# A change to a kernel

A Trainium2 kernel in raw Bass. Each change is traced through the code before it is run; then its result is given, and at the end why.

## The inputs

The reference program's inputs, by name, type and shape:

~~~text
L0_attn_x: float32 [4, 2048, 256]
L0_attn_sin: float32 [1369, 16]
L0_attn_cos: float32 [1369, 16]
L0_attn_w_qkv: float32 [256, 768]
L0_attn_b_qkv: float32 [768]
L0_attn_w_proj: float32 [256, 256]
L0_attn_b_proj: float32 [256]
L0_ffn_w_gate: float32 [704, 256]
L0_ffn_w_up: float32 [704, 256]
L0_ffn_w_down: float32 [256, 704]
~~~

## The kernel

This version passes the check below. Parts that the changes do not touch are left out, as marked.

~~~python
from contextlib import ExitStack
import concourse.bass as bass
from concourse import mybir
F32 = mybir.dt.float32
BF16 = mybir.dt.bfloat16
I32 = mybir.dt.int32
ALU = mybir.AluOpType
ACT = mybir.ActivationFunctionType
AX = mybir.AxisListType
P = 128
B, N, C = 4, 2048, 256
H, DH = 16, 16
HALF = DH // 2
G = B * H
ROPE = 1369
PRE = N - ROPE
FF = 704
FH = FF // 2
BLK = 16
CT = C // P
CHUNK = 512
CHUNKS = N // CHUNK
NCH = B * CHUNKS
KT = N // P
TILES = B * KT
SCALE = 0.25
EPS = 1e-5
PARTS = 3
STACK = 6 * DH
ROWS = STACK + PARTS
UNROLL = 4
FK = [(0, 128), (128, 128), (256, FH - 256)]
BELOW = 1.0 + 2.0 ** -22
# ... lines 34 to 41 stand in the diff
    def __init__(self, eng, i):
        self.eng, self.i, self.products = eng, i, {}
    def __mul__(self, k):
        if k not in self.products:
            self.products[k] = self.eng.snap(self.i * k)
        return self.products[k]
class At:
    def __init__(self, i, c):
        self.i, self.c, self.u = i, c, c % UNROLL
    def times(self, k, plus=0):
        return self.i * (UNROLL * k) + (self.c * k + plus)
    def back(self, steps):
        return At(self.i, self.c - steps)
    def static(self, c):
        return isinstance(self.i, int) and self.c == c
    def quad(self, k, plus=0):
        return self.i * k + (self.c // UNROLL * k + plus)
def wait_after(eng, sem, value):
    if not isinstance(value, int) or value > 0:
        eng.wait_ge(sem, value)
def run_steps(eng, total, stages):
    longest = max(lag for lag, _ in stages)
    first = -(-(longest + UNROLL) // UNROLL) * UNROLL
    last = total // UNROLL * UNROLL
    def straight(s):
        for lag, fn in stages:
            if 0 <= s - lag < total:
                fn(At(0, s - lag))
    if last - first < UNROLL:
        first = last = total + longest
    for s in range(first):
        straight(s)
    if last > first:
        with eng.Fori(0, (last - first) // UNROLL) as register:
            i = Turn(eng, register)
            for u in range(UNROLL):
                for lag, fn in stages:
# ... lines 79 to 91 stand in the diff
    with ctx:
        def sb(name, shape, dt=F32):
            return ctx.enter_context(nc.sbuf_tensor(name, shape, dt))
# ... lines 95 to 101 stand in the diff
        v_all = sb("v_all", [P, B * H * KT * DH])
        wgT = sb("wgT", [P, CT, FF])
        wuT = sb("wuT", [P, CT, FF])
        wdT = sb("wdT", [P, 6, C])
        wp = sb("wp", [P, CT, C])
        bp_bc = sb("bp_bc", [P, C])
# ... lines 108 to 111 left out
        def carve():
            at = [0]
            def take(words, pattern=None, dt=F32, **dims):
                a = arena[:, at[0]:at[0] + words]
                at[0] += words
                assert at[0] <= arena_words
                if dt != F32:
                    a = a.bitcast(dt)
                return a.rearrange(pattern, **dims) if pattern else a
            return take
        take = carve()
# ... lines 123 to 131 left out
        bqk = take(4)
        bv_bc = take(C)
        WB = (6 * C + 6 * C + 2 * FF) // BLK
        take = carve()
        w_nat = take(WB * BLK)
        w_xn = take(WB * BLK)
        w_m = take(WB * BLK)
        w_am, w_sc, w_inv = take(WB), take(WB), take(WB)
        take = carve()
        qs = [take(N // 2, dt=BF16) for _ in range(4)]
        ks = [take(N // 2, dt=BF16) for _ in range(4)]
        pt = [take(N) for _ in range(2)]
        vs = [take(KT * 32, "p (t d) -> p t d", t=KT) for _ in range(2)]
        ost = [take(CHUNK) for _ in range(2)]
        mx = [take(KT * CHUNKS, "p (q c) -> p q c", c=CHUNKS) for _ in range(2)]
# ... lines 147 to 153 stand in the diff
        y_r = [take(C) for _ in range(4)]
        x1_r = [take(C) for _ in range(4)]
        xh_r = [take(C) for _ in range(4)]
        xm_r = [take(C) for _ in range(2)]
        xhT_r = [take(C, "p (c t) -> p c t", c=CT) for _ in range(2)]
        y2_r = [take(C) for _ in range(4)]
# ... lines 160 to 163 left out
        sum1, sum2, var1, var2 = (take(4) for _ in range(4))
        x_am, x_sc, x_inv = ([take(C // BLK) for _ in range(2)] for _ in range(3))
        h_am, h_sc, h_inv = ([take(FF // BLK) for _ in range(2)] for _ in range(3))
        hh_r = [v_all[:, i * FF:(i + 1) * FF] for i in range(4)]
        hm_r = [v_all[:, (4 + i) * FF:(5 + i) * FF] for i in range(2)]
        e_r = [v_all[:, (6 + i) * FF:(7 + i) * FF] for i in range(2)]
# ... lines 170 to 178 stand in the diff
        qk_psum, qk_out, v_psum, v_out = (sem(n) for n in ("qk_psum", "qk_out", "v_psum", "v_out"))
        rot_ready, rotsin, t1_done, qr_done, p1_done, r1_done, p2_done, parts_ready = (sem(n) for n in (
# ... lines 181 to 192 stand in the diff
        y2_done, y2_step, std2_done, ln2_step, o_done = (sem(n) for n in ("y2_done", "y2_step", "std2_done", "ln2_step", "o_done"))
        wg_n = w_nat[:, 0:6 * C].rearrange("p (r c) -> p r c", c=C)
        wu_n = w_nat[:, 6 * C:12 * C].rearrange("p (r c) -> p r c", c=C)
        wd_n = w_nat[:, 12 * C:].rearrange("p (r f) -> p r f", f=FF)
        LEFT = FF - 5 * P
        block = ctx.enter_context(nc.Block())
        @block.sync
        def _(sp):
            for dst, src in ((wg_n, w_gate), (wu_n, w_up)):
                sp.dma_start(dst[:, 0:5, :], src[0:5 * P, :].rearrange("(r p) c -> p r c", p=P)).then_inc(wffn_in, 16)
# ... lines 203 to 216 left out
            def load_x(n):
                wait_after(sp, v_psum, n.times(2, -2))
                sp.dma_start(xt[n.u % 2], xT.rearrange("(c p) t -> p c t", p=P)[:, :, bass.ds(n.times(CHUNK), CHUNK)]
                             ).then_inc(xt_in[n.u % 2], 16)
            def store_parts(n):
                sp.wait_ge(parts_ready, n.times(1, 1))
                for j in range(PARTS):
                    dst = qk_dram[n.quad(1)].rearrange("m j s h d t -> j (s h d) m t")
                    sp.dma_start(dst[j, :, :, n.u * CHUNK:(n.u + 1) * CHUNK], part[n.u % 2][:, j]
                                 ).then_inc(parts_out[n.u % 2], 16)
# ... lines 227 to 260 stand in the diff
            with sp.Fori(1, B) as b:
                with sp.Fori(0, KT // 4) as q:
                    for c in range(4):
                        load_tile(b, q, c)
        @block.tensor
        def _(pe):
# ... lines 267 to 269 left out
            for nat in (wg_n, wu_n):
                for ct in range(CT):
                    for r0, nr in ((0, 4), (4, 2)):
                        wait_after(pe, wt_out, n - 3)
                        for r in range(r0, r0 + nr):
                            rows = min(P, FF - r * P)
                            mm = nc.tensor.transpose(ps[:, n % 4, (r - r0) * P:(r - r0) * P + rows],
# ... lines 277 to 289 left out
            def project(n):
                p = n.u % 2
                pe.wait_ge(xt_in[p], n.quad(32, 16 * (n.u // 2 + 1)))
                for m in range(4):
                    wait_after(pe, qk_out, n.times(4, m - 3))
                    for c in range(CT):
                        mm = nc.tensor.matmul(ps[:, m, :], wqk[:, c, m * P:(m + 1) * P], xt[p][:, c],
                                              start=(c == 0), stop=(c == CT - 1))
                    mm.then_inc(qk_psum, 1)
                for v in range(2):
                    wait_after(pe, v_out, n.times(2, v - 1))
                    for t in range(2):
                        for c in range(CT):
                            mm = nc.tensor.matmul(ps[:, 4 + v, t * C:(t + 1) * C],
                                                  xt[p][:, c, (2 * v + t) * P:(2 * v + t + 1) * P], wv[:, c],
                                                  start=(c == 0), stop=(c == CT - 1))
                    mm.then_inc(v_psum, 1)
            run_steps(pe, NCH, [(0, project)])
            pe.wait_ge(b_const, 2)
# ... lines 309 to 327 stand in the diff
            def t_tile(g, kb, qb):
# ... lines 329 to 375 stand in the diff
            pe.wait_ge(s_done, G * TILES_S)
            def proj(n):
                pe.wait_ge(att_n, n.times(1, 1))
                wait_after(pe, y_done, n.times(1))
                for ct in range(CT):
                    mm = nc.tensor.matmul(ps[:, 0, 0:C], at_r[n.u][:, ct], wp[:, ct], start=(ct == 0), stop=(ct == CT - 1))
                mm.then_inc(proj_psum, 1)
            def xT_tile(n):
                pe.wait_ge(xh_done, n.times(1, 1))
                wait_after(pe, hT_out, n.times(2, -4))
                for ct in range(CT):
                    mm = nc.tensor.transpose(ps[:, 1, ct * P:(ct + 1) * P], xh_r[n.u][:, ct * P:(ct + 1) * P], ident[:, :])
                mm.then_inc(xhT_psum, 1)
            def gate_up(n):
                pe.wait_ge(xhT_out, n.times(1, 1))
                for hf in range(2):
                    wait_after(pe, h_done, n.times(2, hf - 1))
                    for ct in range(CT):
                        for w, bank in ((wgT, 2 + 2 * hf), (wuT, 3 + 2 * hf)):
                            mm = nc.tensor.matmul(ps[:, bank, 0:FH], xhT_r[n.u % 2][:, ct], w[:, ct, hf * FH:(hf + 1) * FH],
# ... lines 396 to 417 left out
        def _(act):
# ... lines 419 to 425 left out
            for hf in range(2):
                for r in range(CT):
# ... lines 428 to 431 left out
                    nc.scalar.activation(wdT[0:nf, 3 * hf + 2, r * P:(r + 1) * P], ps[0:nf, n % 4, 2 * P:3 * P],
                                         ACT.Copy).then_inc(wt_out, 1)
                    n += 1
            act.wait_ge(wa_in, 64)
            act.wait_ge(prep, 4)
            act.wait_ge(wt_out, 12)
            def qk_out_of_psum(n):
                p = n.u % 2
                wait_after(act, t1_done, n.times(1, -1))
# ... lines 441 to 447 stand in the diff
                    nc.scalar.activation(rot[p][a:a + 64], q_f[p][b:b + 64], ACT.Copy).then_inc(rot_ready, 1)
            run_steps(act, NCH, [(0, qk_out_of_psum)])
# ... lines 450 to 495 stand in the diff
                nc.scalar.activation(x1_r[n.u], y_r[n.u], ACT.Identity, bias=shift1[:, n.u:n.u + 1],
                                     scale=rstd1[:, n.u:n.u + 1]).then_inc(x1_done, 1)
            def norm2(n):
                act.wait_ge(ln2_step, n.quad(LN_STEPS, LN_STEPS))
                wait_after(act, out_st[n.u], n.quad(16))
                nc.scalar.activation(o_r[n.u], y2_r[n.u], ACT.Identity, bias=shift2[:, n.u:n.u + 1],
                                     scale=rstd2[:, n.u:n.u + 1]).then_inc(o_done, 1)
# ... lines 503 to 505 left out
            def xT_out(n):
                act.wait_ge(xhT_psum, n.times(1, 1))
                wait_after(act, gu_psum, n.times(2, -2))
                nc.scalar.activation(xhT_r[n.u % 2], ps[:, 1, 0:C].rearrange("p (c t) -> p c t", c=CT),
                                     ACT.Copy).then_inc(xhT_out, 1)
            def hT_out_of_psum(n):
                wait_after(act, dn_psum, n.times(1, -1))
                for hf, bank in enumerate((6, 1)):
                    act.wait_ge(hT_psum, n.times(2, hf + 1))
                    nf = FK[2][1]
                    nc.scalar.activation(hT_r[n.u % 2][:, 3 * hf:3 * hf + 2], ps[:, bank, 0:2 * P]
# ... lines 517 to 560 stand in the diff
            nc.vector.tensor_tensor(w_nat.rearrange("p (b e) -> p b e", e=BLK), w_xn.rearrange("p (b e) -> p b e", e=BLK),
                                    w_sc.unsqueeze(2).broadcast_to([P, WB, BLK]), ALU.mult).then_inc(w_quant, 1)
            nc.vector.memset(cos_t[:, 0:PRE], 1.0).then_inc(prep, 1)
            nc.vector.memset(sin_t[:, 0:PRE], 0.0).then_inc(prep, 1)
# ... lines 565 to 571 stand in the diff
            def times_cos(n):
                p = n.u % 2
                dve.wait_ge(qk_out, n.times(4, 4))
                wait_after(dve, parts_ready, n.times(1, -1))
                nc.vector.tensor_tensor(rop[p], q_f[p], cos_t[:, n.u * CHUNK:(n.u + 1) * CHUNK].unsqueeze(1)
                                        .broadcast_to([P, 4, CHUNK]), ALU.mult).then_inc(t1_done, 1)
# ... lines 578 to 591 left out
            def v_out_of_psum(n):
                for v in range(2):
# ... lines 594 to 596 left out
                    dst = v_all[:, bass.ds(base, H * KT * DH)].rearrange("p (h t d) -> p t h d", h=H, t=KT)
                    nc.vector.tensor_tensor(dst[:, k0:k0 + 2], ps[:, 4 + v, :].rearrange("p (t h d) -> p t h d", t=2, h=H),
                                            bv_bc.rearrange("p (h d) -> p h d", h=H).unsqueeze(1)
                                            .broadcast_to([P, 2, H, DH]), ALU.add).then_inc(v_out, 1)
            run_steps(dve, NCH, [(2, other_parts), (0, times_cos), (0, v_out_of_psum), (1, rope_and_first_part)])
            def maxima(g):
# ... lines 603 to 622 stand in the diff
                if n.u != 3:
                    return
                at = lambda k: n.quad(VAR_STEPS, k)
                dve.wait_ge(in_bn, n.times(1, 1))
                nc.vector.tensor_tensor(ln_d, bn[:, :, 1], bn[:, :, 4], ALU.subtract).then_inc(step, 1)
                nc.vector.tensor_tensor(var, bn[:, :, 2], bn[:, :, 5], ALU.add).then_inc(step, 1)
                nc.vector.tensor_tensor(sums, bn[:, :, 1], bn[:, :, 4], ALU.add).then_inc(step, 1)
                dve.wait_ge(step, at(3))
                nc.vector.tensor_tensor(ln_d, ln_d, ln_d, ALU.mult).then_inc(step, 1)
# ... lines 632 to 635 left out
            def inverse_std(n, sums, var, sd, r, shift, done, step, used):
                if n.u != 3:
                    return
                at = lambda k: n.quad(LN_STEPS, k)
                def link(k, ins):
                    ins.then_inc(step, 1)
                    dve.wait_ge(step, at(k))
                dve.wait_ge(done, n.quad(1, 1))
                wait_after(dve, used, n.times(1, -3))
                link(1, nc.vector.reciprocal(sd, sd))
                link(2, nc.vector.tensor_tensor(ln_t, sd, sd, ALU.mult))
                link(3, nc.vector.tensor_tensor(ln_t, ln_t, var, ALU.mult))
                link(4, nc.vector.tensor_scalar(ln_t, ln_t, -0.5, 1.5, ALU.mult, ALU.add))
# ... lines 649 to 657 stand in the diff
                wait_after(dve, x1_done, n.times(1, -3))
                nc.vector.tensor_tensor(y_r[n.u], ps[:, 0, 0:C], xr_r[n.u], ALU.add).then_inc(y_done, 1)
                dve.wait_ge(y_done, n.times(1, 1))
                nc.vector.bn_stats(bn1[:, n.u], y_r[n.u]).then_inc(y_step, 1)
                variance(n, bn1, sum1, var1, y_step, var1_step)
            def residual2(n):
                dve.wait_ge(dn_psum, n.times(1, 1))
                wait_after(dve, o_done, n.times(1, -3))
                nc.vector.tensor_tensor(y2_r[n.u], ps[:, 7, 0:C], x1_r[n.u], ALU.add).then_inc(y2_done, 1)
# ... lines 667 to 703 stand in the diff
            nc.gpsimd.memset(wu_n[LEFT:P, 5, :], 0.0).then_inc(w_pad, 1)
            pool.wait_ge(prep, 4)
            def times_sin(n):
                p = n.u % 2
                pool.wait_ge(rot_ready, n.times(2, 2))
                nc.gpsimd.tensor_tensor(rot[p], rot[p], sin_t[:, n.u * CHUNK:(n.u + 1) * CHUNK].unsqueeze(1)
                                        .broadcast_to([P, 4, CHUNK]), ALU.mult).then_inc(rotsin, 1)
# ... lines 711 to 718 left out
            for s in range(4):
                mm = nc.gpsimd.memset(ks[s][96:99, :], 1.0)
# ... lines 721 to 723 left out
            for p in range(2):
                nc.gpsimd.memset(vs[p][:, :, DH + 1:], 0.0)
                mm = nc.gpsimd.memset(vs[p][:, :, DH:DH + 1], 1.0)
# ... lines 727 to 732 left out
            def split_maxima(g):
                for r in range(CHUNKS):
                    at = lambda k: g.times(3 * CHUNKS, 3 * r + k)
                    p, q = g.u % 2, slice(4 * r, 4 * r + 4)
                    pool.wait_ge(neg_max, g.times(CHUNKS, r + 1))
                    nc.gpsimd.tensor_tensor(mp[p][:, q, 0], nm[p][:, q], ones[:, :], ALU.mult).then_inc(m_step, 1)
                    pool.wait_ge(m_step, at(1))
                    nc.gpsimd.tensor_tensor(res[p][:, q], nm[p][:, q], mp[p][:, q, 0], ALU.subtract).then_inc(m_step, 1)
                    pool.wait_ge(m_step, at(2))
                    nc.gpsimd.tensor_tensor(mp[p][:, q, 1], res[p][:, q], ones[:, :], ALU.mult).then_inc(m_step, 1)
                    pool.wait_ge(m_step, at(3))
# ... lines 744 to 760 stand in the diff
                v = t.rearrange("p (b e) -> p b e", e=BLK)
                nc.gpsimd.tensor_tensor(t, t, m, ALU.subtract).then_inc(step, 1)
                pool.wait_ge(step, at)
                nc.gpsimd.tensor_tensor(v, v, sc.unsqueeze(2).broadcast_to([P, blocks, BLK]), ALU.mult).then_inc(done, 1)
            def round_x(n):
                pool.wait_ge(xq_step, n.times(8, 8))
                rounded(xh_r[n.u], xm_r[n.u % 2], x_sc[n.u % 2], xr_step, n.times(1, 1), xh_done, C // BLK)
            def round_h(n):
# ... lines 769 to 775 stand in the diff
def kernel(**inputs):
    import numpy as np
    import concourse.bacc as bacc
    from concourse.bass_utils import run_bass_kernel_spmd
    a = {k.removeprefix("L0_"): np.asarray(v) for k, v in inputs.items()}
# ... lines 781 to 787 stand in the diff
        "sinT": a["attn_sin"].T,
        "cosT": a["attn_cos"].T,
        "w_qk": halves_first(w[:, 0:2 * C]),
        "w_v": w[:, 2 * C:],
        "b_qk": halves_first(b[None, 0:2 * C]).reshape(4, P).T,
        "b_v": b[2 * C:],
# ... lines 794 to 808 left out
~~~

## The check

Each version is built for the chip and then run in the instruction-level simulator with its race detector on. The run must end, and the outputs must be finite and agree with the reference within bounds. A version can fail by a data race, a semaphore race, a deadlock, NaN or inf, wrong values, a read of memory that it has not written, or a refusal by the build. The simulator fills memory that was never written with NaN and refuses most reads of bytes that still belong to an earlier tile. The race detector takes semaphore waits and drains, with what follows from them, as order. Queue order serves between TensorE's matmuls and transposes, except in the row-tile case below; on another engine it does not order a compute instruction's write after an earlier compute instruction's read, whatever the distance. It also counts as data races, when nothing orders them, two engines on one PSUM bank and 32-partition quadrant, reads included; two matmuls from different row tiles of one tiling mode into one bank and quadrant; and two Pool instructions in which different Q7 cores both read or both write the same 16 partitions, the cores being counted from each operand's start partition. A wait on an engine's compute instruction covers its earlier compute instructions. Most reads of SBUF or PSUM bytes last written under another tensor's name are refused, padding included.

## Change 1, to the kernel above

~~~diff
--- before.py
+++ after.py
@@ -34,8 +34,15 @@
 ROUND = 1.5 * 2.0 ** 22
 EXPONENT = 0x7F800000
 TILES_S = KT * CHUNKS
-S_BANKS, T_BANKS = 3, 3
-M_AFTER = (5, 9, 13)
+S_BANKS, T_BANKS, O_BANK = 4, 3, 7
+AHEAD = 4
+RING = []
+for _i in range(TILES_S):
+    RING.append(("s", _i, 0))
+    if _i == AHEAD - 1:
+        RING.append(("m", CHUNKS - 1, -1))
+    elif _i % 16 == AHEAD - 1:
+        RING.append(("m", _i // 16 - 1, 0))
 VAR_STEPS = 6
 LN_STEPS = 6
 class Turn:
@@ -79,13 +86,25 @@
                     fn(At(i, first + u - lag))
         for s in range(last, total + longest):
             straight(s)
-def bank_of(i, banks):
-    return i % banks if i < TILES_S - 1 else 1
-def before_in_bank(i, banks):
+def ring_place(kind, i):
+    return next(q for q, (k, j, _) in enumerate(RING) if (k, j) == (kind, i))
+def t_bank(i):
+    return S_BANKS + (i % T_BANKS if i < TILES_S - 1 else 1)
+def before_in_bank(i):
     d = 1
-    while bank_of((i - d) % TILES_S, banks) != bank_of(i, banks):
+    while t_bank((i - d) % TILES_S) != t_bank(i):
         d += 1
     return d
+def each_head(eng, first, fn):
+    turns = (G - first) // UNROLL
+    for g in range(first):
+        fn(At(0, g))
+    with eng.Fori(0, turns) as register:
+        i = Turn(eng, register)
+        for j in range(UNROLL):
+            fn(At(i, first + j))
+    for g in range(first + turns * UNROLL, G):
+        fn(At(0, g))
 def layer_kernel(nc, x, xT, sinT, cosT, w_qk, w_v, b_qk, b_v, w_proj, b_proj, w_gate, w_up, w_down, eye, out):
     nc.disable_value_cache = True
     ctx = ExitStack()
@@ -95,7 +114,9 @@
         def sem(name):
             return ctx.enter_context(nc.semaphore(name))
         qk_dram = nc.dram_tensor("qk_parts", (B, 4, PARTS, 2, 8, HALF, N), BF16, kind="Internal").ap()
+        qk_heads = qk_dram.rearrange("b (m k) j s h d t -> (b m) k j s h d t", k=2)
         att_dram = nc.dram_tensor("att", (G, DH + 1, N), F32, kind="Internal").ap()
+        inv_dram = nc.dram_tensor("inverse_sums", (G, N), F32, kind="Internal").ap()
         ps = ctx.enter_context(nc.psum_tensor("ps", [P, 8, 512], F32))
         ident = sb("ident", [P, P])
         ident16 = sb("ident16", [P, P], BF16)
@@ -147,7 +168,7 @@
         nm = [take(KT) for _ in range(2)]
         res = [take(KT) for _ in range(2)]
         mp = [take(KT * 2, "p (q j) -> p q j", dt=BF16, q=KT) for _ in range(2)]
-        take = carve()
+        sum_t = [take(KT) for _ in range(4)]
         at_r = [take(CT * P, "p (c t) -> p c t", c=CT) for _ in range(4)]
         sm_r = [take(CT * P, "p (c t) -> p c t", c=CT) for _ in range(4)]
         xr_r = [take(C) for _ in range(4)]
@@ -170,9 +191,11 @@
         ident_in, wffn_in, wa_in, tab_in, wp_in = (sem(n) for n in ("ident_in", "wffn_in", "wa_in", "tab_in", "wp_in"))
         xt_in = [sem(f"xt_in{i}") for i in range(2)]
         slot_in = [sem(f"slot_in{i}") for i in range(4)]
+        sum_in = [sem(f"sum_in{i}") for i in range(4)]
         c_in = [sem(f"c_in{i}") for i in range(4)]
         parts_out = [sem(f"parts_out{i}") for i in range(2)]
         o_store = [sem(f"o_store{i}") for i in range(2)]
+        inv_out = [sem(f"inv_out{i}") for i in range(4)]
         out_st = [sem(f"out_st{i}") for i in range(4)]
         w_pad, filled, w_step, w_quant, prep = (sem(n) for n in ("w_pad", "filled", "w_step", "w_quant", "prep"))
         wt_psum, wt_out, b_const = sem("wt_psum"), sem("wt_out"), sem("b_const")
@@ -181,12 +204,12 @@
             "rot_ready", "rotsin", "t1_done", "qr_done", "p1_done", "r1_done", "p2_done", "parts_ready"))
         s_psum, s_done, neg_max, m_step, m_split = (sem(n) for n in ("s_psum", "s_done", "neg_max", "m_step", "m_split"))
         mt_psum, mt_out, t_psum, p_ready = (sem(n) for n in ("mt_psum", "mt_out", "t_psum", "p_ready"))
-        pv_step, v_staged, o_out = (sem(n) for n in ("pv_step", "v_staged", "o_out"))
-        recip, att_n, xb_done, proj_psum, y_done, y_step = (sem(n) for n in (
-            "recip", "att_n", "xb_done", "proj_psum", "y_done", "y_step"))
+        pv_step, v_staged, o_out, inverted = (sem(n) for n in ("pv_step", "v_staged", "o_out", "inverted"))
+        att_n, xb_done, proj_psum, y_done, y_step = (sem(n) for n in (
+            "att_n", "xb_done", "proj_psum", "y_done", "y_step"))
         std1_done, ln1_step, x1_done = sem("std1_done"), sem("ln1_step"), sem("x1_done")
         xq_step, xr_step, xh_done, xhT_psum, xhT_out = (sem(n) for n in ("xq_step", "xr_step", "xh_done", "xhT_psum", "xhT_out"))
-        gu_psum, e_done, e1_done, si_step, h_done = (sem(n) for n in ("gu_psum", "e_done", "e1_done", "si_step", "h_done"))
+        gu_psum, e_done, h_done = (sem(n) for n in ("gu_psum", "e_done", "h_done"))
         hq_step, hr_step, hq_done, hT_psum, hT_out, dn_psum = (sem(n) for n in (
             "hq_step", "hr_step", "hq_done", "hT_psum", "hT_out", "dn_psum"))
         var1_step, var2_step = sem("var1_step"), sem("var2_step")
@@ -227,34 +250,63 @@
             run_steps(sp, NCH, [(0, load_x), (3, store_parts)])
             for p in range(2):
                 sp.wait_ge(parts_out[p], 16 * PARTS * NCH // 2)
-            def load_stacks(b, m, wait_from=0):
-                for h8 in range(8):
-                    slot = h8 % 4
-                    if h8 >= wait_from:
-                        sp.wait_ge(t_psum, b * (H * TILES_S) + (8 * m + h8 - 3) * TILES_S)
-                    for i, j in enumerate((0, 0, 0, 1, 1, 2)):
-                        sp.dma_start(qs[slot][DH * i:DH * i + DH, :], qk_dram[b, m, j, :, h8]).then_inc(slot_in[slot], 16)
-                    for i, n in ((0, 3), (3, 2), (5, 1)):
-                        sp.dma_start(ks[slot][DH * i:DH * i + DH * n, :], qk_dram[b, 2 + m, 0:n, :, h8]
-                                     ).then_inc(slot_in[slot], 16)
-            load_stacks(0, 0, wait_from=4)
-            load_stacks(0, 1)
-            with sp.Fori(1, B) as b:
-                load_stacks(b, 0)
-                load_stacks(b, 1)
-            for p in range(2):
-                sp.wait_ge(o_store[p], 16 * CHUNKS * (G // 2 + 1))
+            def load_stack(bm, h8):
+                slot = h8 % 4
+                for i, j in enumerate((0, 0, 0, 1, 1, 2)):
+                    sp.dma_start(qs[slot][DH * i:DH * i + DH, :], qk_heads[bm, 0, j, :, h8]).then_inc(slot_in[slot], 16)
+                for i, n in ((0, 3), (3, 2), (5, 1)):
+                    sp.dma_start(ks[slot][DH * i:DH * i + DH * n, :], qk_heads[bm, 1, 0:n, :, h8]
+                                 ).then_inc(slot_in[slot], 16)
+            def head(bm, c):
+                g = bm * 8 + c if isinstance(bm, int) else G // 2
+                g1, g2, g3, bm4 = (k if isinstance(bm, int) else sp.snap(k) for k in (
+                    bm * 8 + (c - 1), bm * 8 + (c - 2), bm * 8 + (c - 3), bm + (c + 4) // 8))
+                if 1 <= g <= G:
+                    sp.wait_ge(o_out, bm * 8 + c)
+                    for qb in range(CHUNKS):
+                        sp.dma_start(att_dram[g1, :, qb * CHUNK:(qb + 1) * CHUNK],
+                                     ost[(c - 1) % 2][32 * qb:32 * qb + DH + 1, :]).then_inc(o_store[(c - 1) % 2], 16)
+                if 2 <= g <= G + 1:
+                    if g >= 6:
+                        sp.wait_ge(inv_out[(c - 2) % 4], bm * 32 + 16 * ((c - 6) // 4 + 1))
+                    sp.wait_ge(o_store[c % 2], bm * (64 * CHUNKS) + 16 * CHUNKS * ((c - 2) // 2 + 2))
+                    sp.dma_start(sum_t[(c - 2) % 4], att_dram[g2, DH, :].rearrange("(p t) -> p t", p=P)
+                                 ).then_inc(sum_in[(c - 2) % 4], 16)
+                if g >= 3:
+                    sp.wait_ge(inverted, bm * 8 + (c - 2))
+                    sp.dma_start(inv_dram[g3].rearrange("(p t) -> p t", p=P), sum_t[(c - 3) % 4]
+                                 ).then_inc(inv_out[(c - 3) % 4], 16)
+                if g < G - 4:
+                    sp.wait_ge(t_psum, bm * (8 * TILES_S) + (c + 1) * TILES_S)
+                    load_stack(bm4, (c + 4) % 8)
+            for h8 in range(4):
+                load_stack(0, h8)
+            for c in range(8):
+                head(0, c)
+            with sp.Fori(1, G // 8 - 1) as bm:
+                for c in range(8):
+                    head(bm, c)
+            for c in range(8):
+                head(G // 8 - 1, c)
             att_v = att_dram.rearrange("(b g) r t -> b g r t", b=B)
+            inv_v = inv_dram.rearrange("(b g) t -> b g t", b=B)
             def load_tile(b, q, c):
                 if not isinstance(q, int):
                     sp.wait_ge(y_done, b * KT + q * 4 + (c - 3))
                 for ct in range(CT):
-                    src = att_v[b, ct * 8:ct * 8 + 8, :, bass.ds(q * (4 * P) + c * P, P)]
-                    sp.dma_start(at_r[c][:, ct], src[:, 0:DH]).then_inc(c_in[c], 16)
-                    sp.dma_start(sm_r[c][:, ct], src[:, DH:DH + 1].broadcast_to([8, DH, P])).then_inc(c_in[c], 16)
+                    heads, tokens = slice(ct * 8, ct * 8 + 8), bass.ds(q * (4 * P) + c * P, P)
+                    sp.dma_start(at_r[c][:, ct], att_v[b, heads, 0:DH, tokens]).then_inc(c_in[c], 16)
+                    sp.dma_start(sm_r[c][:, ct], inv_v[b, heads, tokens].unsqueeze(1).broadcast_to([8, DH, P])
+                                 ).then_inc(c_in[c], 16)
                 sp.dma_start(xr_r[c], x[bass.ds(b * N + q * (4 * P) + c * P, P), :]).then_inc(c_in[c], 16)
             for c in range(4):
                 load_tile(0, 0, c)
+            for c in range(3):
+                head(G // 8, c)
+            for p in range(2):
+                sp.wait_ge(o_store[p], 16 * CHUNKS * (G // 2 + 1))
+            for p in range(4):
+                sp.wait_ge(inv_out[p], 16 * G // 4)
             with sp.Fori(1, KT // 4) as q:
                 for c in range(4):
                     load_tile(0, q, c)
@@ -309,19 +361,32 @@
             pe.wait_ge(prep, 5)
             pe.wait_ge(qk_out, 4 * NCH)
             pe.wait_ge(v_out, 2 * NCH)
+            def ring_free(g, q):
+                back = q - S_BANKS
+                if g.static(0) and back >= 0 and RING[back][2] < 0:
+                    back -= S_BANKS
+                if g.static(0) and back < 0:
+                    return
+                kind, i, head_off = RING[back]
+                h = g.back((1 if back < 0 else 0) - head_off)
+                if kind == "s":
+                    pe.wait_ge(s_done, h.times(TILES_S, i + 1))
+                else:
+                    pe.wait_ge(mt_out, h.times(CHUNKS, i + 1))
             def s_tile(g, i):
                 if i == 0:
                     pe.wait_ge(slot_in[g.u], g.quad(144, 144))
-                wait_after(pe, s_done, g.times(TILES_S, i - before_in_bank(i, S_BANKS) + 1))
+                q = ring_place("s", i)
+                ring_free(g, q)
                 qt, kc = i // CHUNKS, i % CHUNKS
-                nc.tensor.matmul(ps[:, bank_of(i, S_BANKS), :], qs[g.u][0:STACK, qt * P:(qt + 1) * P],
+                nc.tensor.matmul(ps[:, q % S_BANKS, :], qs[g.u][0:STACK, qt * P:(qt + 1) * P],
                                  ks[g.u][0:STACK, kc * CHUNK:(kc + 1) * CHUNK],
                                  start=True, stop=True).then_inc(s_psum, 1)
             def m_tile(g, r):
                 pe.wait_ge(m_split, g.times(CHUNKS, r + 1))
-                wait_after(pe, mt_out, g.times(CHUNKS, r))
-                wait_after(pe, o_out, g.times(1, -1))
-                bank = ps[96:99, 6 + g.u % 2, :].bitcast(BF16)
+                q = ring_place("m", r)
+                ring_free(g.back(RING[q][2]), q)
+                bank = ps[96:99, q % S_BANKS, :].bitcast(BF16)
                 for t in range(4):
                     mm = nc.tensor.transpose(bank[:, t * P:(t + 1) * P], mp[g.u % 2][:, 4 * r + t, 0:PARTS], ident16[:, :])
                 mm.then_inc(mt_psum, 1)
@@ -329,47 +394,45 @@
                 i = kb * CHUNKS + qb
                 if kb == 0:
                     pe.wait_ge(mt_out, g.times(CHUNKS, qb + 1))
-                wait_after(pe, p_ready, g.times(TILES_S, i - before_in_bank(i, T_BANKS) + 1))
-                nc.tensor.matmul(ps[:, S_BANKS + bank_of(i, T_BANKS), :], ks[g.u][0:ROWS, kb * P:(kb + 1) * P],
+                wait_after(pe, p_ready, g.times(TILES_S, i - before_in_bank(i) + 1))
+                nc.tensor.matmul(ps[:, t_bank(i), :], ks[g.u][0:ROWS, kb * P:(kb + 1) * P],
                                  qs[g.u][0:ROWS, qb * CHUNK:(qb + 1) * CHUNK],
                                  start=True, stop=True).then_inc(t_psum, 1)
             def pv(g, kb):
                 if kb == 0:
                     pe.wait_ge(v_staged, g.times(1, 1))
+                    wait_after(pe, o_out, g.times(1))
                 pe.wait_ge(p_ready, g.times(TILES_S, CHUNKS * (kb + 1)))
                 for qb in range(CHUNKS):
-                    mm = nc.tensor.matmul(ps[32 * qb:32 * qb + 32, 6 + g.u % 2, :], vs[g.u % 2][:, kb, :],
+                    mm = nc.tensor.matmul(ps[32 * qb:32 * qb + 32, O_BANK, :], vs[g.u % 2][:, kb, :],
                                           pt[kb % 2][:, qb * CHUNK:(qb + 1) * CHUNK],
                                           start=(kb == 0), stop=(kb == KT - 1))
                 mm.then_inc(pv_step, 1)
             def head(g):
-                nxt, made, last = g.back(-1), 0, g.static(G - 1)
+                nxt, after = g.back(-1), g.back(-2)
                 for kb in range(KT):
-                    due = 0 if last else min(TILES_S, (kb + 1) * TILES_S // (KT - 1))
                     for qb in range(CHUNKS):
                         t_tile(g, kb, qb)
-                        for _ in range((due - made) // (CHUNKS - qb)):
-                            s_tile(nxt, made)
-                            made += 1
-                    if kb in M_AFTER and not last:
-                        m_tile(nxt, M_AFTER.index(kb))
+                        i = kb * CHUNKS + qb + AHEAD
+                        if i < TILES_S and not g.static(G - 1):
+                            s_tile(nxt, i)
+                        elif i >= TILES_S and not g.static(G - 1) and not g.static(G - 2):
+                            s_tile(after, i - TILES_S)
+                    if kb % 4 == 3 and not g.static(G - 1):
+                        m_tile(nxt, kb // 4)
                     if kb:
                         pv(g, kb - 1)
                     elif not g.static(0):
                         pv(g.back(1), KT - 1)
-                if not last:
-                    m_tile(nxt, CHUNKS - 1)
-            for i in range(TILES_S):
-                s_tile(At(0, 0), i)
-            for r in range(CHUNKS):
-                m_tile(At(0, 0), r)
-            head(At(0, 0))
-            with pe.Fori(0, G // 4 - 1) as register:
-                i = Turn(pe, register)
-                for j in range(4):
-                    head(At(i, 1 + j))
-            for g in range(G - 3, G):
-                head(At(0, g))
+            for kind, i, head_off in RING:
+                if kind == "s":
+                    s_tile(At(0, 0), i)
+                elif not head_off:
+                    m_tile(At(0, 0), i)
+            for i in range(AHEAD):
+                s_tile(At(0, 1), i)
+            m_tile(At(0, 0), CHUNKS - 1)
+            each_head(pe, 1, head)
             pv(At(0, G - 1), KT - 1)
             pe.wait_ge(wp_in, 32)
             pe.wait_ge(o_out, G)
@@ -441,7 +504,7 @@
                 for m in range(4):
                     act.wait_ge(qk_psum, n.times(4, m + 1))
                     nc.scalar.activation(q_f[p][:, m], ps[:, m, :], ACT.Identity, bias=bqk[:, m:m + 1],
-                                         scale=SCALE if m < 2 else 1.0).then_inc(qk_out, 1)
+                                         scale=1.0 if m % 2 else SCALE).then_inc(qk_out, 1)
                 act.wait_ge(qk_out, n.times(4, 4))
                 wait_after(act, qr_done, n.times(1, -1))
                 for a, b in ((0, 64), (64, 0)):
@@ -450,46 +513,30 @@
             act.sem_inc(o_store[0], 16 * CHUNKS)
             act.sem_inc(o_store[1], 16 * CHUNKS)
             def maxima(g, r):
+                bank = ring_place("m", r) % S_BANKS
                 act.wait_ge(mt_psum, g.times(CHUNKS, r + 1))
                 nc.scalar.activation(qs[g.u][96:99, r * CHUNK:(r + 1) * CHUNK],
-                                     ps[96:99, 6 + g.u % 2, :].bitcast(BF16)[:, 0:CHUNK], ACT.Copy).then_inc(mt_out, 1)
+                                     ps[96:99, bank, :].bitcast(BF16)[:, 0:CHUNK], ACT.Copy).then_inc(mt_out, 1)
             def out_of_psum(g):
                 act.wait_ge(pv_step, g.times(KT, KT))
                 act.wait_ge(o_store[g.u % 2], g.quad(32 * CHUNKS, 16 * CHUNKS * (g.u // 2 + 1)))
-                nc.scalar.activation(ost[g.u % 2], ps[:, 6 + g.u % 2, :], ACT.Copy).then_inc(o_out, 1)
-            def store(g):
-                act.wait_ge(o_out, g.times(1, 1))
-                for qb in range(CHUNKS):
-                    act.dma_start(att_dram[g.times(1), :, qb * CHUNK:(qb + 1) * CHUNK],
-                                  ost[g.u % 2][32 * qb:32 * qb + DH + 1, :]).then_inc(o_store[g.u % 2], 16)
+                nc.scalar.activation(ost[g.u % 2], ps[:, O_BANK, :], ACT.Copy).then_inc(o_out, 1)
             def head(g):
-                nxt, last = g.back(-1), g.static(G - 1)
                 for kb in range(KT):
                     wait_after(act, pv_step, g.times(KT, kb - 1))
                     for qb in range(CHUNKS):
                         i = kb * CHUNKS + qb
                         act.wait_ge(t_psum, g.times(TILES_S, i + 1))
                         nc.scalar.activation(pt[kb % 2][:, qb * CHUNK:(qb + 1) * CHUNK],
-                                             ps[:, S_BANKS + bank_of(i, T_BANKS), :], ACT.Exp).then_inc(p_ready, 1)
+                                             ps[:, t_bank(i), :], ACT.Exp).then_inc(p_ready, 1)
                         if not g.static(0) and kb == 1 and qb == 0:
                             out_of_psum(g.back(1))
-                    if not g.static(0) and kb == 1:
-                        store(g.back(1))
-                    if kb in M_AFTER and not last:
-                        maxima(nxt, M_AFTER.index(kb))
-                if not last:
-                    maxima(nxt, CHUNKS - 1)
+                    if kb % 4 == 3 and not g.static(G - 1):
+                        maxima(g.back(-1), kb // 4)
             for r in range(CHUNKS):
                 maxima(At(0, 0), r)
-            head(At(0, 0))
-            with act.Fori(0, G // 4 - 1) as register:
-                i = Turn(act, register)
-                for j in range(4):
-                    head(At(i, 1 + j))
-            for g in range(G - 3, G):
-                head(At(0, g))
+            each_head(act, 1, head)
             out_of_psum(At(0, G - 1))
-            store(At(0, G - 1))
             def norm1(n):
                 act.wait_ge(ln1_step, n.quad(LN_STEPS, LN_STEPS))
                 wait_after(act, y2_done, n.times(1, -3))
@@ -517,44 +564,53 @@
                                          .rearrange("p (k t) -> p k t", k=2), ACT.Copy)
                     nc.scalar.activation(hT_r[n.u % 2][0:nf, 3 * hf + 2], ps[0:nf, bank, 2 * P:3 * P],
                                          ACT.Copy).then_inc(hT_out, 1)
-            def one_plus_exp(n):
+            def silu(n):
+                wait_after(act, h_done, n.times(2, -2))
                 for hf in range(2):
-                    e = e_r[n.u % 2][:, hf * FH:(hf + 1) * FH]
                     act.wait_ge(gu_psum, n.times(2, hf + 1))
-                    nc.scalar.activation(e, ps[:, 2 + 2 * hf, 0:FH], ACT.Exp, scale=-1.0).then_inc(e_done, 1)
-                    act.wait_ge(e_done, n.times(2, hf + 1))
-                    nc.scalar.activation(e, e, ACT.Identity, bias=1.0).then_inc(e1_done, 1)
+                    nc.scalar.activation(e_r[n.u % 2][:, hf * FH:(hf + 1) * FH], ps[:, 2 + 2 * hf, 0:FH], ACT.Silu
+                                         ).then_inc(e_done, 1)
             def std(n, step, var, sd, done):
                 if n.u == 3:
                     act.wait_ge(step, n.quad(VAR_STEPS, VAR_STEPS))
                     nc.scalar.activation(sd, var, ACT.Sqrt).then_inc(done, 1)
             run_steps(act, TILES, [
-                (14, norm2), (6, norm1), (7, xT_out), (9, hT_out_of_psum), (7, one_plus_exp),
+                (14, norm2), (6, norm1), (7, xT_out), (9, hT_out_of_psum), (7, silu),
                 (2, lambda n: std(n, var1_step, var1, std1, std1_done)),
                 (10, lambda n: std(n, var2_step, var2, std2, std2_done)), (14, store_out)])
             for c in range(4):
                 act.wait_ge(out_st[c], 16 * TILES // 4)
         @block.vector
         def _(dve):
-            def quantise(x, xn, m, am, sc, inv, step, at, blocks):
-                def link(k, ins):
-                    ins.then_inc(step, 1)
-                    dve.wait_ge(step, at(k))
+            def quantise(jobs):
                 def v(a):
                     return a.rearrange("p (b e) -> p b e", e=BLK)
-                def bc(a):
+                def bc(a, blocks):
                     return a.unsqueeze(2).broadcast_to([P, blocks, BLK])
-                link(1, nc.vector.tensor_reduce(am, v(x), AX.X, ALU.max, apply_absolute_value=True))
-                nc.vector.tensor_scalar(sc, am, 1.0 / 6.0, 1e-12, ALU.mult, ALU.max).then_inc(step, 1)
-                link(3, nc.vector.tensor_scalar(inv, am, BELOW / 6.0, 1e-12 * BELOW, ALU.mult, ALU.max))
-                link(4, nc.vector.reciprocal(inv, inv))
-                link(5, nc.vector.tensor_tensor(v(xn), v(x), bc(inv), ALU.mult))
-                link(6, nc.vector.tensor_scalar(m.bitcast(I32), xn.bitcast(I32), EXPONENT, None, ALU.bitwise_and))
-                link(7, nc.vector.tensor_scalar(m, m, 1.0, ROUND, ALU.max, ALU.mult))
-                return nc.vector.tensor_tensor(xn, xn, m, ALU.add)
+                for k in range(1, 9):
+                    for x, xn, m, am, sc, inv, step, at, blocks in jobs:
+                        if k > 1:
+                            dve.wait_ge(step, at({3: 1, 4: 2}.get(k, k - 1)))
+                        if k == 1:
+                            ins = nc.vector.tensor_reduce(am, v(x), AX.X, ALU.max, apply_absolute_value=True)
+                        elif k == 2:
+                            ins = nc.vector.tensor_scalar(inv, am, BELOW / 6.0, 1e-12 * BELOW, ALU.mult, ALU.max)
+                        elif k == 3:
+                            ins = nc.vector.tensor_scalar(sc, am, 1.0 / 6.0, 1e-12, ALU.mult, ALU.max)
+                        elif k == 4:
+                            ins = nc.vector.reciprocal(inv, inv)
+                        elif k == 5:
+                            ins = nc.vector.tensor_tensor(v(xn), v(x), bc(inv, blocks), ALU.mult)
+                        elif k == 6:
+                            ins = nc.vector.tensor_scalar(m.bitcast(I32), xn.bitcast(I32), EXPONENT, None, ALU.bitwise_and)
+                        elif k == 7:
+                            ins = nc.vector.tensor_scalar(m, m, 1.0, ROUND, ALU.max, ALU.mult)
+                        else:
+                            ins = nc.vector.tensor_tensor(xn, xn, m, ALU.add)
+                        ins.then_inc(step, 1)
             dve.wait_ge(w_pad, 1)
             dve.wait_ge(wffn_in, 80)
-            quantise(w_nat, w_xn, w_m, w_am, w_sc, w_inv, w_step, lambda k: k, WB).then_inc(w_step, 1)
+            quantise([(w_nat, w_xn, w_m, w_am, w_sc, w_inv, w_step, lambda k: k, WB)])
             dve.wait_ge(w_step, 8)
             nc.vector.tensor_tensor(w_xn, w_xn, w_m, ALU.subtract).then_inc(w_quant, 1)
             dve.wait_ge(w_quant, 1)
@@ -565,7 +621,7 @@
             dve.wait_ge(tab_in, 64)
             nc.vector.tensor_scalar(sin_t[0:64, PRE:N], sin_t[0:64, PRE:N], -1.0, None, ALU.mult).then_inc(prep, 1)
             dve.wait_ge(wa_in, 64)
-            nc.vector.tensor_scalar(bqk[:, 0:2], bqk[:, 0:2], SCALE, None, ALU.mult).then_inc(prep, 1)
+            nc.vector.tensor_scalar(bqk[:, 0:4:2], bqk[:, 0:4:2], SCALE, None, ALU.mult).then_inc(prep, 1)
             dve.wait_ge(ident_in, 16)
             nc.vector.tensor_copy(ident16[:, :], ident[:, :]).then_inc(prep, 1)
             dve.wait_ge(prep, 5)
@@ -603,20 +659,21 @@
                 for i in range(TILES_S):
                     qt, kc = i // CHUNKS, i % CHUNKS
                     dve.wait_ge(s_psum, g.times(TILES_S, i + 1))
-                    nc.vector.tensor_reduce(mx[g.u % 2][:, qt, kc:kc + 1], ps[:, bank_of(i, S_BANKS), :], AX.X,
+                    nc.vector.tensor_reduce(mx[g.u % 2][:, qt, kc:kc + 1], ps[:, ring_place("s", i) % S_BANKS, :], AX.X,
                                             ALU.max).then_inc(s_done, 1)
                     if i % 16 == 15:
                         dve.wait_ge(s_done, g.times(TILES_S, i + 1))
                         r = i // 16
                         nc.vector.tensor_reduce(nm[g.u % 2][:, 4 * r:4 * r + 4], mx[g.u % 2][:, 4 * r:4 * r + 4], AX.X,
                                                 ALU.max, negate=True).then_inc(neg_max, 1)
-            maxima(At(0, 0))
-            with dve.Fori(0, G // 4 - 1) as register:
-                i = Turn(dve, register)
-                for j in range(4):
-                    maxima(At(i, 1 + j))
+                    if i == 47 and not (isinstance(g.i, int) and g.c < 3):
+                        invert_sums(g.back(3))
+            def invert_sums(g):
+                dve.wait_ge(sum_in[g.u], g.quad(16, 16))
+                nc.vector.reciprocal(sum_t[g.u], sum_t[g.u]).then_inc(inverted, 1)
+            each_head(dve, 3, maxima)
             for g in range(G - 3, G):
-                maxima(At(0, g))
+                invert_sums(At(0, g))
             dve.wait_ge(pv_step, G * KT)
             dve.wait_ge(o_out, G)
             def variance(n, bn, sums, var, in_bn, step):
@@ -649,9 +706,6 @@
                 link(5, nc.vector.tensor_tensor(r, sd, ln_t, ALU.mult))
                 nc.vector.scalar_tensor_tensor(out=shift, in0=sums, scalar=-0.5, in1=r,
                                                op0=ALU.mult, op1=ALU.mult).then_inc(step, 1)
-            def sum_inverse(n):
-                dve.wait_ge(c_in[n.u], n.quad(80, 80))
-                nc.vector.reciprocal(sm_r[n.u], sm_r[n.u]).then_inc(recip, 1)
             def residual1(n):
                 dve.wait_ge(proj_psum, n.times(1, 1))
                 dve.wait_ge(xb_done, n.times(1, 1))
@@ -667,37 +721,33 @@
                 dve.wait_ge(y2_done, n.times(1, 1))
                 nc.vector.bn_stats(bn2[:, n.u], y2_r[n.u]).then_inc(y2_step, 1)
                 variance(n, bn2, sum2, var2, y2_step, var2_step)
-            def quantise_x(n):
+            def job_x(n):
                 p = n.u % 2
                 dve.wait_ge(x1_done, n.times(1, 1))
                 wait_after(dve, xhT_psum, n.times(1, -3))
                 wait_after(dve, xh_done, n.times(1, -1))
-                quantise(x1_r[n.u], xh_r[n.u], xm_r[p], x_am[p], x_sc[p], x_inv[p], xq_step,
-                         lambda k: n.times(8, k), C // BLK).then_inc(xq_step, 1)
-            def quantise_h(n):
+                return (x1_r[n.u], xh_r[n.u], xm_r[p], x_am[p], x_sc[p], x_inv[p], xq_step, lambda k: n.times(8, k), C // BLK)
+            def job_h(n):
                 p = n.u % 2
-                nb = FH // BLK
                 wait_after(dve, hq_done, n.times(2, -2))
-                for hf in range(2):
-                    cols, blks = slice(hf * FH, (hf + 1) * FH), slice(hf * nb, (hf + 1) * nb)
-                    dve.wait_ge(h_done, n.times(2, hf + 1))
-                    quantise(hh_r[n.u][:, cols], hh_r[n.u][:, cols], hm_r[p][:, cols], h_am[p][:, blks], h_sc[p][:, blks],
-                             h_inv[p][:, blks], hq_step, lambda k: n.times(16, 8 * hf + k), nb).then_inc(hq_step, 1)
+                dve.wait_ge(h_done, n.times(2, 2))
+                return (hh_r[n.u], hh_r[n.u], hm_r[p], h_am[p], h_sc[p], h_inv[p], hq_step, lambda k: n.times(8, k), FF // BLK)
+            def quantise_xh(n):
+                quantise([job_x(n)] + ([job_h(n.back(2))] if n.c >= 2 else []))
+            def quantise_last_h(n):
+                if n.static(TILES - 2) or n.static(TILES - 1):
+                    quantise([job_h(n)])
             def silu_up(n):
                 wait_after(dve, hT_psum, n.times(2, -6))
                 for hf in range(2):
                     cols = slice(hf * FH, (hf + 1) * FH)
-                    e, h = e_r[n.u % 2][:, cols], hh_r[n.u][:, cols]
-                    dve.wait_ge(e1_done, n.times(2, hf + 1))
-                    nc.vector.reciprocal(e, e).then_inc(si_step, 1)
-                    dve.wait_ge(si_step, n.times(4, 2 * hf + 1))
-                    nc.vector.tensor_tensor(h, ps[:, 2 + 2 * hf, 0:FH], e, ALU.mult).then_inc(si_step, 1)
-                    dve.wait_ge(si_step, n.times(4, 2 * hf + 2))
-                    nc.vector.tensor_tensor(h, ps[:, 3 + 2 * hf, 0:FH], h, ALU.mult).then_inc(h_done, 1)
+                    dve.wait_ge(e_done, n.times(2, hf + 1))
+                    nc.vector.tensor_tensor(hh_r[n.u][:, cols], ps[:, 3 + 2 * hf, 0:FH], e_r[n.u % 2][:, cols],
+                                            ALU.mult).then_inc(h_done, 1)
             run_steps(dve, TILES, [
                 (3, lambda n: inverse_std(n, sum1, var1, std1, rstd1, shift1, std1_done, ln1_step, x1_done)),
                 (11, lambda n: inverse_std(n, sum2, var2, std2, rstd2, shift2, std2_done, ln2_step, o_done)),
-                (10, residual2), (2, residual1), (1, sum_inverse), (6, quantise_x), (8, quantise_h), (7, silu_up)])
+                (10, residual2), (2, residual1), (6, quantise_xh), (8, quantise_last_h), (7, silu_up)])
         @block.gpsimd
         def _(pool):
             nc.gpsimd.memset(wg_n[LEFT:P, 5, :], 0.0)
@@ -744,17 +794,11 @@
                     nc.gpsimd.tensor_tensor(mp[p][:, q, 2], res[p][:, q], mp[p][:, q, 1], ALU.subtract).then_inc(m_split, 1)
                     if r == 0:
                         stage_v(g)
-            split_maxima(At(0, 0))
-            with pool.Fori(0, G // 4 - 1) as register:
-                i = Turn(pool, register)
-                for j in range(4):
-                    split_maxima(At(i, 1 + j))
-            for g in range(G - 3, G):
-                split_maxima(At(0, g))
+            each_head(pool, 1, split_maxima)
             pool.wait_ge(wp_in, 32)
             pool.wait_ge(pv_step, G * KT)
             def normalise(n):
-                pool.wait_ge(recip, n.times(1, 1))
+                pool.wait_ge(c_in[n.u], n.quad(80, 80))
                 nc.gpsimd.tensor_tensor(at_r[n.u], at_r[n.u], sm_r[n.u], ALU.mult).then_inc(att_n, 1)
                 nc.gpsimd.tensor_tensor(xr_r[n.u], xr_r[n.u], bp_bc[:, :], ALU.add).then_inc(xb_done, 1)
             def rounded(t, m, sc, step, at, done, blocks):
@@ -769,7 +813,7 @@
                 p, nb = n.u % 2, FH // BLK
                 for hf in range(2):
                     cols = slice(hf * FH, (hf + 1) * FH)
-                    pool.wait_ge(hq_step, n.times(16, 8 * hf + 8))
+                    pool.wait_ge(hq_step, n.times(8, 8))
                     rounded(hh_r[n.u][:, cols], hm_r[p][:, cols], h_sc[p][:, hf * nb:(hf + 1) * nb], hr_step,
                             n.times(2, hf + 1), hq_done, nb)
             run_steps(pool, TILES, [(1, normalise), (6, round_x), (8, round_h)])
@@ -781,7 +825,7 @@
     x, w, b = a["attn_x"], a["attn_w_qkv"], a["attn_b_qkv"]
     def halves_first(t):
         rows = t.shape[0]
-        return t.reshape(rows, 4, 8, 2, HALF).transpose(0, 1, 3, 2, 4).reshape(rows, 2 * C)
+        return t.reshape(rows, 2, 2, 8, 2, HALF).transpose(0, 2, 1, 4, 3, 5).reshape(rows, 2 * C)
     arrays = {
         "x": x.reshape(B * N, C),
         "xT": x.reshape(B * N, C).T,
~~~

### Trace

1. Hunks in order.
   - Constants: `S_BANKS, T_BANKS, O_BANK = 4, 3, 7`, `AHEAD`, and a `RING` of S tiles and max transposes.
   - Helpers `ring_place`, `t_bank`, `before_in_bank`, `each_head`.
   - New DRAM view `qk_heads` and tensor `inv_dram`. `sum_t` is carved, and the `carve()` before the tail buffers is gone.
   - Semaphores `sum_in`, `inv_out` and `inverted` are added; `recip`, `e1_done` and `si_step` are removed.
   - SP: `load_stack`, then `head` (stores, sums, inverses, stacks), with the first four tile loads of batch 0 ahead of the last heads.
   - PE: `ring_free`, `s_tile`, `m_tile`, `pv`, `head`.
   - ACT: scale by parity, `maxima` bank, stores moved away, `silu`.
   - DVE: interleaved `quantise`, `invert_sums`, one `hq_step` group per tile, `silu_up`.
   - Pool: `each_head`, `normalise` on `c_in`, `round_h` count. Host: column order.

2. Space and aliasing. The attention carve takes 4096 + 4096 + 4096 + 1024 + 1024 + 128 + 32 + 32 + 64 + 64 = 14656 words, and the tail buffers follow it. `arena_words` and some takes are left out, so the total cannot be formed. Do early `load_tile(0, 0, c)` writes meet live attention data? `at_r`, `sm_r` and `xr_r` now start behind `sum_t`, so they are disjoint.

3. Ring layout. S0..S3 sit at 0..3, m3 at 4, S4..S19 at 5..20, m0 at 21, S20..S35 at 22..37, m1 at 38, S36..S51 at 39..54, m2 at 55, S52..S63 at 56..67. The length is 68, a multiple of 4, so `q % S_BANKS` continues across heads. m3 has offset -1: it stands in the next head's part of the ring.

4. Does PE issue in ring order? In `head(g)`, `i = kb * CHUNKS + qb + AHEAD`. At kb=3 the last S is 19, then m0; at kb=7 it is 35, then m1; at kb=11 it is 51, then m2. At kb=15, i is 64..67, giving S0..S3 of head g+2, then m3 of head g+1. That matches the ring in a middle trip.

5. `ring_free` at the start. Head 0, q=8: back=4 has offset -1, so back becomes 0 and the wait is s_done >= 1. Head 1, q=0: back=-4 is S60 of head 0, s_done >= 61. Head 1, q=8: back=4 is m3 with h = head 0, mt_out >= 4. `m_tile(At(0,0), 3)` calls `ring_free(At(0,1), 4)`: back=0 and s_done >= 65. S0 of head 1 was issued just before by `for i in range(AHEAD)`, and DVE reaches it in `maxima(At(0,1))`. The start holds.

6. T banks. `t_bank(63)` is 5, and the previous user of that bank is tile 61, so d=2. For i=0, d=4 gives p_ready >= 64g-3, tile 60 of the previous head. O bank: `pv(g, 0)` waits o_out >= g. ACT makes it after the first exp of kb=1, whose T tile PE issues before that pv. No cycle there.

7. Sums. SP at head k waits o_out >= k, stores head k-1, loads the sums of head k-2, waits inverted >= k-2, and writes head k-3. DVE inverts k-3 at i=47 of `maxima(k)`, which runs during PE head k-1. Its sum_in needs SP head k-1, hence o_out >= k-1 from kb=1 of PE head k-1, whereas tile 47 is issued at kb=10. At c=2, the o_store[0] wait is 64*2 = 128: 64 from `sem_inc` plus four stores. This closes.

8. Loop ends. `each_head(pe, 1, head)`: turns = 63//4 = 15, so head 0, the loop 1..60, and straight 61, 62, 63. DVE: `each_head(dve, 3, maxima)` gives 0..2, the loop 3..62, then 63, then `invert_sums` 61..63. Each head adds exactly 64 to `s_done`, so the final value is 64*64 = 4096.

9. PE head 62, the next to last. Here `nxt` is `At(0, 63)` and `after` is `At(0, 64)`. At kb=15 the branch for i >= TILES_S requires `not g.static(G - 2)`, so S0..S3 of head 64 are not issued, as is right. Then `if kb % 4 == 3 and not g.static(G - 1): m_tile(nxt, kb // 4)` runs `m_tile(At(0, 63), 3)`.

10. What does that transpose wait on? `pe.wait_ge(m_split, g.times(CHUNKS, r + 1))` asks 63*4+4 = 256, which Pool reaches from the 64 tiles of head 63. Next come `q = ring_place("m", 3)` = 4 and `ring_free(g.back(RING[q][2]), q)` = `ring_free(At(0, 64), 4)`. back = 0. Neither exception applies, since both require `g.static(0)` and c is 64. `kind, i, head_off = RING[0]` is ("s", 0, 0), and h stays head 64. The call is `pe.wait_ge(s_done, h.times(TILES_S, i + 1))`, which is 64*64 + 1 = 4097.

11. Can any increment bring 4097? The printed `then_inc(s_done, 1)` is only the reduce inside `maxima(g)`, run for 64 heads with 64 tiles each. DVE itself would need s_psum > 4096 for another, and PE skipped those tiles. The printed line after the heads, `pe.wait_ge(s_done, G * TILES_S)`, agrees that 4096 is the full count. PE therefore stands for ever in head 62. ACT then waits in `maxima(nxt, 3)` on mt_psum >= 256, and DVE later on pv_step >= G*KT.

12. Remaining places, briefly. ACT `silu` waits h_done 2n-2 before reusing `e_r`. `silu_up` reads one PSUM input and one SBUF input, which is legal on VectorE. `quantise` waits: k=3 waits for 1, k=4 for 2, and k=5 for 4, which covers both. `job_h(n.back(2))` runs at step n+6, the old lag of 8, and `quantise_last_h` takes tiles 62 and 63. Host order "(m k)" with k as q/k agrees with `scale=1.0 if m % 2 else SCALE` and `bqk[:, 0:4:2]`. None of these fails sooner.

13. Weighing. The 4097 wait is a plain count, independent of schedule, and no exception exists for the ring's end as one does for its beginning. The earlier heads showed no race or bad read. The forecast is a hang in the attention phase, at the last max transpose of head 63.

Verdict before the run: it deadlocks (chance of passing: 3 in 100).

### Result

The version deadlocked.

~~~text
DeadlockException: Deadlock detected!
simulate(): machine quiescent with 33 timeline(s) still parked — deadlock:
  core 0 I-11870: parked on SemWait { wait: SyncWait { sync_type: semaphore, id: 156, ant_name: Some("mt_psum"), wait_mode: sem_ge_imm, wait_value: Some(256), wait_reg: None }, receive_overhead_ns: 8 }
  core 0 I-15515: parked on SemWait { wait: SyncWait { sync_type: semaphore, id: 112, ant_name: Some("sum_in1"), wait_mode: sem_ge_imm, wait_value: Some(256), wait_reg: None }, receive_overhead_ns: 7 }
  core 0 I-17955: parked on SemWait { wait: SyncWait { sync_type: semaphore, id: 160, ant_name: Some("pv_step"), wait_mode: sem_ge_imm, wait_value: Some(1024), wait_reg: None }, receive_overhead_ns: 8 }
  core 0 I-1832: parked on SemWait { wait: SyncWait { sync_type: semaphore, id: 162, ant_name: Some("o_out"), wait_mode: sem_ge_imm, wait_value: Some(63), wait_reg: None }, receive_overhead_ns: 0 }
  core 0 I-7935: parked on SemWait { wait: SyncWait { sync_type: semaphore, id: 152, ant_name: Some("s_done"), wait_mode: sem_ge_imm, wait_value: Some(4097), wait_reg: None }, receive_overhead_ns: 29 }
[cut]
~~~

## Trying a fix

Step 10 found this: the message's `s_done` wait for 4097 is PE's, for m3 of head 63, while `mt_psum` 256 is ACT's. The repair must name the bank's real last user, S60 of head 63, whose count is 63*64+61 = 4093.

~~~diff
--- before.py
+++ after.py
@@ -363,5 +363,5 @@
             pe.wait_ge(v_out, 2 * NCH)
             def ring_free(g, q):
-                back = q - S_BANKS
+                back = q - S_BANKS * (2 if g.static(G) else 1)
                 if g.static(0) and back >= 0 and RING[back][2] < 0:
                     back -= S_BANKS
~~~

Only m3 of head 63 passes `g.static(G)`; its `back` becomes -4, S60 of head 63, and 4093 is reachable. Heads 62 and 63 then finish, giving `o_out` 64 and `pv_step` 1024. SP's last counts close: `o_store[0]` 2112, `inv_out[2]` 240, then 256 each. The main risk is the tail, never reached before: fused `quantise`, `silu` and left-out stages could hide a race, though the printed waits balance. Chance of passing: 85 in 100.

The patched version passed the check.

The run confirms that with the 4093 wait the heads and the tail finish without a deadlock or race and with right values; a chip was not tried. The patch cures the fault and gives nothing up. It adds no order either: `m_tile` already waits for `m_split` at 256, which follows all the reduces of head 63. So the "must" of the try is too strong: leaving out this one `s_done` wait would be safe as well. No printed place shows the same slip. The counts of the tail were exercised too, though no run tested its hunks alone.

## Why change 1 failed

The deciding rule comes from the code: a wait needs enough increments. Before the change, `m_tile` waited on `mt_out` and `o_out` of earlier work, never on a following head. A chip would hang too (not run); the Trainium skill's page on debugging hangs lists unsatisfiable semaphore waits as a cause.

The trace in hindsight. The forecast was right, and by the real cause. Steps 9 to 11 decided it.

Step 11 is false in "DVE later on pv_step >= G*KT". DVE first runs `invert_sums(At(0, 61))`, whose wait is 16·15+16 = 256 on `sum_in1`, the value in the message.

Step 2 left the arena total open because `arena_words` is left out. The run got past the build and the patched version shares the layout, so that doubt is settled for the build and the check.

To carry over. When a bank ring lets one head's item stand among the next head's tiles, work out its wait at the last head as well as the first, and compare the value with the total number of increments the code can make.
